# A change to a kernel

A Trainium2 kernel in raw Bass. Each change is traced through the code before it is run; then its result is given, and at the end why.

## The inputs

From the reference program:

~~~python
kernel_name = 'mk_sandwich_d1_jaxref_r8_de2e92'
_drawn_inputs = setup_inputs
def setup_inputs(seed: int=0):
    np.random.seed(seed)
    _w = jnp.asarray
    def _L0_attn_setup():
        import jax, jax.numpy as jnp
        import numpy as np
        DIM = 128
        HEADS = 16
        DIM_HEAD = 64
        SCALE = DIM_HEAD ** (-0.5)
        def _split_heads(t):
            b, n, _ = t.shape
            return t.reshape(b, n, HEADS, DIM_HEAD).transpose(0, 2, 1, 3)
        key = jax.random.key(seed)
        ks = jax.random.split(key, 7)
        init = lambda k, shape: jax.random.normal(k, shape, dtype=jnp.float32) * shape[0] ** (-0.5)
        return {'x': jax.random.normal(ks[0], (4, 512, DIM), dtype=jnp.float32), 'Wq': init(ks[1], (DIM, HEADS * DIM_HEAD)), 'Wk': init(ks[2], (DIM, HEADS * DIM_HEAD)), 'Wv': init(ks[3], (DIM, HEADS * DIM_HEAD)), 'Wg': init(ks[4], (DIM, HEADS * DIM_HEAD)), 'bg': jnp.zeros((HEADS * DIM_HEAD,), dtype=jnp.float32), 'Wo': init(ks[5], (HEADS * DIM_HEAD, DIM))}
    _L0_attn_in = _L0_attn_setup()
    def _L0_ffn_setup():
        import jax, jax.numpy as jnp
        import numpy as np
        DIM = 128
        def _reference_tuple_inner(x, W_r, W_k, W_v, mu_r, mu_k):
            B, T, C = x.shape
            x_prev = jnp.concatenate([jnp.zeros((B, 1, C), x.dtype), x[:, :-1, :]], axis=1)
            xr = mu_r * x + (1.0 - mu_r) * x_prev
            xk = mu_k * x + (1.0 - mu_k) * x_prev
            r = jax.nn.sigmoid(jnp.einsum('btc,dc->btd', xr, W_r))
            k = jnp.einsum('btc,dc->btd', xk, W_k)
            k_act = jnp.square(jax.nn.relu(k))
            out = r * jnp.einsum('btc,dc->btd', k_act, W_v)
            new_state = x[:, -1, :]
            return (out, new_state)
        key = jax.random.key(seed)
        ks = jax.random.split(key, 6)
        B, T, C = (8, 256, DIM)
        x = jax.random.normal(ks[0], (B, T, C), dtype=jnp.float32)
        s = 1.0 / np.sqrt(C)
        W_r = jax.random.uniform(ks[1], (C, C), jnp.float32, -s, s)
        W_k = jax.random.uniform(ks[2], (C, C), jnp.float32, -s, s)
        W_v = jax.random.uniform(ks[3], (C, C), jnp.float32, -s, s)
        mu_r = jax.random.uniform(ks[4], (C,), jnp.float32)
        mu_k = jax.random.uniform(ks[5], (C,), jnp.float32)
        return {'x': x, 'W_r': W_r, 'W_k': W_k, 'W_v': W_v, 'mu_r': mu_r, 'mu_k': mu_k}
    _L0_ffn_in = _L0_ffn_setup()
    _d = {'L0_attn_x': _L0_attn_in['x'], 'L0_attn_Wq': _L0_attn_in['Wq'], 'L0_attn_Wk': _L0_attn_in['Wk'], 'L0_attn_Wv': _L0_attn_in['Wv'], 'L0_attn_Wg': _L0_attn_in['Wg'], 'L0_attn_bg': _L0_attn_in['bg'], 'L0_attn_Wo': _L0_attn_in['Wo'], 'L0_ffn_W_r': _L0_ffn_in['W_r'], 'L0_ffn_W_k': _L0_ffn_in['W_k'], 'L0_ffn_W_v': _L0_ffn_in['W_v'], 'L0_ffn_mu_r': _L0_ffn_in['mu_r'], 'L0_ffn_mu_k': _L0_ffn_in['mu_k']}
    _x0 = _d['L0_attn_x']
    _d['L0_attn_x'] = jax.random.normal(jax.random.fold_in(jax.random.key(seed), 1), (8, 512, 128), dtype=_x0.dtype)
    del _x0
    return _d
def setup_inputs(seed=0):
    import zlib
    import numpy as np
    out = dict(_drawn_inputs(seed))
    spreads = {'L0_attn_bg': (0.0, 0.329)}
    factors = {}
    for name, (base, spread) in spreads.items():
        noise = np.random.default_rng([zlib.crc32(name.encode()), seed]).standard_normal(out[name].shape)
        drawn = base * np.exp(spread * noise) if base else spread * noise
        out[name] = jnp.asarray(drawn.astype(out[name].dtype))
    for name, factor in factors.items():
        out[name] = (out[name] * factor).astype(out[name].dtype)
    return out
~~~

## The kernel

This version passes the check below. Parts that the changes do not touch are left out, as marked.

~~~python
from contextlib import ExitStack
import numpy as np
import concourse.bass as bass
from concourse import mybir
F32 = mybir.dt.float32
F32R = mybir.dt.float32r
ACT = mybir.ActivationFunctionType
ALU = mybir.AluOpType
P = 128
B, T, C = 8, 512, 128
H, D = 16, 64
HD = H * D
NT = T // P
NC = HD // P
NK = NT * HD // T
HALF = 512
PAIRS = NC // 2
DW = 32
KVW = D + 2
YB = 4
RING = 4
A_LAG = 3
WO_LAG = 2
EPS = 1e-5
KV_SCALE = 0.5 * D ** -0.5
def constants():
    p = np.arange(P)
    ident = np.eye(P)
# ... lines 29 to 39 left out
def sandwich(nc, x, Wq, Wk, Wv, Wg, bg, Wo, W_r, W_k, W_v, mu_r, mu_k, consts, out):
    with ExitStack() as ctx:
        def sb(name, shape, dt=F32):
            return ctx.enter_context(nc.sbuf_tensor(name, shape, dt))
        def sem(name):
            return ctx.enter_context(nc.semaphore(name))
        bank = [ctx.enter_context(nc.psum_tensor(f"bank{i}", [P, HALF], F32)) for i in range(8)]
# ... lines 47 to 51 left out
        dbank = bank[6]
        sbank = bank[7]
        cst = sb("cst", [P, P + NC * P + NC * DW + 2 * H])
        ident = cst[:, 0:P]
# ... lines 56 to 63 left out
        wm_t = sb("wm_t", [P, 3, C])
        mu = sb("mu", [P, 2])
        x_in = sb("x_in", [P, NT, C])
        x_res = sb("x_res", [P, NT, C])
# ... lines 68 to 85 left out
        def rows(n):
            return tail[:, n, :].rearrange("p (t c) -> p t c", c=C)
        attn_t, dx, xr, xk, r_t = (tail[:, n, :] for n in range(5))
        n1, x1, x2n = (rows(n) for n in range(5, 8))
# ... lines 90 to 92 left out
        stats1, mv1, rstd1 = sb("stats1", [P, NT, 6]), sb("mv1", [P, NT, 6]), sb("rstd1", [P, NT])
        stats2, mv2, rstd2 = sb("stats2", [P, NT, 6]), sb("mv2", [P, NT, 6]), sb("rstd2", [P, NT])
        stats3, mv3, rstd3 = sb("stats3", [P, NT, 6]), sb("mv3", [P, NT, 6]), sb("rstd3", [P, NT])
        nmr2, nmr3 = sb("nmr2", [P, NT]), sb("nmr3", [P, NT])
        x2t = sb("x2t", [P, T + 1])
        k_relu, k_act, mix_t = sb("k_relu", [P, T]), sb("k_act", [P, T]), sb("mix_t", [P, T])
        n3, y_out = sb("n3", [P, NT, C]), sb("y_out", [P, NT, C])
        power = sb("power", [P, NT])
        minus1 = sb("minus1", [P, 1])
        ld_w = {n: sem(f"ld_w{n}") for n in "kqgvo"}
        ld_cst, ld_mix, ld_x, ld_res, st_out = (sem(n) for n in ("ld_cst", "ld_mix", "ld_x", "ld_res", "st_out"))
        fills, w_cent, w_hi_ready, w_lo_ready = sem("fills"), sem("w_cent"), sem("w_hi_ready"), sem("w_lo_ready")
        wk_ready = sem("wk_ready")
        sel_ready, wv_ready, wm_tr, wm_ready = sem("sel_ready"), sem("wv_ready"), sem("wm_tr"), sem("wm_ready")
        st0, var0, rs0, xn_ready = sem("st0"), sem("var0"), sem("rs0"), sem("xn_ready")
        xnhi_ready, xnlo_ready, xt_tr = sem("xnhi_ready"), sem("xnlo_ready"), sem("xt_tr")
        xthi_ready, xtlo_ready = sem("xthi_ready"), sem("xtlo_ready")
        yk_ready, yq_ready, yg_ready, zb_ready = sem("yk_ready"), sem("yq_ready"), sem("yg_ready"), sem("zb_ready")
        ek_ready, eq_ready, th_ready = sem("ek_ready"), sem("eq_ready"), sem("th_ready")
        k_ready, khi_ready, klo_ready, k_used = sem("k_ready"), sem("khi_ready"), sem("klo_ready"), sem("k_used")
        q_ready, ktx_ready, ktv_ready, kv_ready = sem("q_ready"), sem("ktx_ready"), sem("ktv_ready"), sem("kv_ready")
        ksum_ready, den_ready, den_out, den_tr = sem("ksum_ready"), sem("den_ready"), sem("den_out"), sem("den_tr")
        zt_step, zt_ready, z_tr = sem("zt_step"), sem("zt_ready"), sem("z_tr")
        z_ready, num_ready, gz_ready, o_ready = sem("z_ready"), sem("num_ready"), sem("gz_ready"), sem("o_ready")
        ohi_ready, olo_ready, o_used, at_ready = sem("ohi_ready"), sem("olo_ready"), sem("o_used"), sem("at_ready")
        attn_tr, st1, var1, rs1, n1_ready = sem("attn_tr"), sem("st1"), sem("var1"), sem("rs1"), sem("n1_ready")
        x1_ready, st2, var2, rs2, x2n_ready = sem("x1_ready"), sem("st2"), sem("var2"), sem("rs2"), sem("x2n_ready")
        x2_tr, x2t_ready, dx_ready = sem("x2_tr"), sem("x2t_ready"), sem("dx_ready")
        xr_ready, xk_ready, mr_ready, mk_ready = sem("xr_ready"), sem("xk_ready"), sem("mr_ready"), sem("mk_ready")
        rt_ready, relu_ready, kact_ready, mv_ready = sem("rt_ready"), sem("relu_ready"), sem("kact_ready"), sem("mv_ready")
        mix_ready, mix_tr, st3, var3 = sem("mix_ready"), sem("mix_tr"), sem("st3"), sem("var3")
        nmr2_ready = sem("nmr2_ready")
        rs3, nmr3_ready, n3_ready, y_ready = sem("rs3"), sem("nmr3_ready"), sem("n3_ready"), sem("y_ready")
        def need(eng, s, b, per, n):
            if isinstance(b, int) and b * per + n <= 0:
                return
            eng.wait_ge(s, b * per + n)
        x_v = x.rearrange("b (t p) c -> b p t c", p=P)
        out_v = out.rearrange("b (t p) c -> b p t c", p=P)
        block = ctx.enter_context(nc.Block())
        @block.sync
        def _(sp):
            def load_centred(n, w):
                sp.dma_start(w_f[n][0:112, :], w[0:112, :]).then_inc(ld_w[n], 16)
                sp.dma_start(w_f[n][112:127, :], w[112:127, :]).then_inc(ld_w[n], 16)
                last = w[C - 1:C, :]
                sp.dma_start(w_last[n][0:112, :], last.to_broadcast([112, HD])).then_inc(ld_w[n], 16)
                sp.dma_start(w_last[n][112:127, :], last.to_broadcast([15, HD])).then_inc(ld_w[n], 16)
            sp.dma_start(x_in[:, :, :], x_v[0]).then_inc(ld_x, 16)
            sp.wait_ge(fills, 1)
            load_centred("k", Wk)
            sp.dma_start(cst[:, :], consts).then_inc(ld_cst, 16)
            load_centred("q", Wq)
            load_centred("v", Wv)
            load_centred("g", Wg)
            sp.dma_start(w_f["g"][C - 1:C, :], bg.rearrange("(a n) -> a n", a=1)).then_inc(ld_w["g"], 16)
            sp.dma_start(wo_f.rearrange("p (j n) -> p j n", j=NC),
                         Wo.rearrange("(j p) n -> p j n", p=P)).then_inc(ld_w["o"], 16)
            for n, w in enumerate((W_r, W_k, W_v)):
                sp.dma_start(wm_raw[:, n, :], w).then_inc(ld_mix, 16)
            for n, m in enumerate((mu_r, mu_k)):
                sp.dma_start(mu[:, n:n + 1], m.rearrange("(c a) -> c a", a=1)).then_inc(ld_mix, 16)
            def body(b, one, two, ahead):
                if ahead:
                    need(sp, xn_ready, b, NT, NT)
                    sp.dma_start(x_in[:, :, :], x_v[b + 1]).then_inc(ld_x, 16)
                if one:
                    need(sp, x1_ready, b, 1, -1)
                    sp.dma_start(x_res[:, :, :], x_v[b - 1]).then_inc(ld_res, 16)
                if two:
                    need(sp, y_ready, b, 1, -1)
                    sp.dma_start(out_v[b - 2], y_out[:, :, :]).then_inc(st_out, 16)
            body(0, False, False, True)
            body(1, True, False, True)
            with sp.Fori(2, B - 1) as b:
                body(b, True, True, True)
            body(B - 1, True, True, False)
            body(B, True, True, False)
            sp.wait_ge(y_ready, B)
            sp.dma_start(out_v[B - 1], y_out[:, :, :]).then_inc(st_out, 16)
            sp.wait_ge(st_out, 16 * B)
        @block.tensor
        def _(pe):
            def split_matmul(dst, s_hi, s_lo, m_hi, m_lo, start=True, stop=True):
                pe.matmul(dst, s_hi, m_hi, start=start, stop=False)
                pe.matmul(dst, s_hi, m_lo, start=False, stop=False)
                return pe.matmul(dst, s_lo, m_hi, start=False, stop=stop)
            def transposes(src):
                for t in range(NT):
                    mm = pe.transpose(sbank[:, P * t:P * t + P], src(t), ident)
                return mm
            def transpose_x(b):
                need(pe, xn_ready, b, NT, NT)
                if isinstance(b, int) and b == 0:
                    pe.wait_ge(ld_cst, 16)
                transposes(lambda t: xn[:, t, :]).then_inc(xt_tr, 1)
            def project_k(b, i):
                t, half = i // 2, i % 2
                cols = slice(HALF * half, HALF * half + HALF)
# ... lines 192 to 215 left out
            def ktv(b, half):
                need(pe, ktx_ready, b, 2, half + 1)
                for pair in range(PAIRS * half, PAIRS * half + PAIRS):
                    for head in range(2):
                        h = 2 * pair + head
                        at = KVW * (pair % PAIRS)
                        mm = pe.matmul(abank[half][D * head:D * head + D, at:at + KVW],
                                       ktx[:, D * h:D * h + D], wv_aug[:, h, :], start=True, stop=True,
                                       tile_position=(0, D * head), skip_group_check=True)
                mm.then_inc(ktv_ready, 1)
            def project_q(b, c):
                if c < 2:
# ... lines 228 to 245 left out
            def denominators(b, half):
# ... lines 247 to 255 left out
                if half == 1:
                    mm.then_inc(den_ready, 1)
            def broadcast_z(b, c):
                if c == 0:
# ... lines 260 to 274 left out
            def project_out(b, c):
                if c == 0:
                    need(pe, z_ready, b, 1, 1)
                need(pe, ohi_ready, b, NC, c + 1)
                need(pe, olo_ready, b, NC, c + 1)
                rows = slice(P * c, P * c + P)
                split_matmul(dbank[:, :], w_hi["o"][:, rows], w_lo["o"][:, rows],
                             o_hi[:, c % RING, :], o_lo[:, c % RING, :],
                             start=c == 0, stop=c == NC - 1).then_inc(o_used, 1)
            def transpose_den(b):
                need(pe, den_out, b, 1, 1)
                for t in range(NT):
                    mm = pe.transpose(dbank[:, P * t:P * t + P], den[:, P * t:P * t + P], ident)
                mm.then_inc(den_tr, 1)
            def transpose_z(b):
                need(pe, zt_ready, b, 2, 2)
                for t in range(NT):
                    mm = pe.transpose(dbank[:, P * t:P * t + P], zt[:, t, :, :], ident)
                mm.then_inc(z_tr, 1)
            def tail_attn(b):
                need(pe, at_ready, b, 1, 1)
                need(pe, n3_ready, b, NT, 0)
                transposes(lambda t: attn_t[:, P * t:P * t + P]).then_inc(attn_tr, 1)
            def tail_x2(b, after):
                need(pe, x2n_ready, b, NT, NT)
                need(pe, xthi_ready, after, 1, 1)
                need(pe, xtlo_ready, after, 1, 1)
                transposes(lambda t: x2n[:, t, :]).then_inc(x2_tr, 1)
            def tail_r(b):
                need(pe, xr_ready, b, 1, 1)
                pe.matmul(sbank[:, :], wm_t[:, 0, :], xr, start=True, stop=True).then_inc(mr_ready, 1)
            def tail_k(b):
                need(pe, xk_ready, b, 1, 1)
                need(pe, rt_ready, b, 1, 1)
                pe.matmul(sbank[:, :], wm_t[:, 1, :], xk, start=True, stop=True).then_inc(mk_ready, 1)
            def tail_v(b):
                need(pe, kact_ready, b, 1, 1)
                pe.matmul(sbank[:, :], wm_t[:, 2, :], k_act[:, :], start=True, stop=True).then_inc(mv_ready, 1)
            def tail_mix(b):
                need(pe, mix_ready, b, 1, 1)
                transposes(lambda t: mix_t[:, P * t:P * t + P]).then_inc(mix_tr, 1)
            def outputs_and_k(b, main, one, two):
                for i in range(NK):
                    for c in ((0, 1), ())[i] if i < 2 else (i,):
                        if one:
                            broadcast_z(b - 1, c)
                            numerator(b - 1, c)
                    if main:
                        project_k(b, i)
                    if main and i >= A_LAG:
                        add_ktx(b, i - A_LAG)
                    if one and i >= WO_LAG:
                        project_out(b - 1, i - WO_LAG)
                    if two and i == 1:
                        tail_x2(b - 2, b - 1 if not main else b)
                    if two and i == 4:
                        tail_r(b - 2)
                    if two and i == 5:
                        tail_k(b - 2)
                    if two and i == 6:
                        tail_v(b - 2)
                    if two and i == 7:
                        tail_mix(b - 2)
            def q_and_gate(b, one, ahead):
# ... lines 339 to 363 left out
                for c in range(2, NC):
# ... lines 365 to 369 left out
                    if first and c == 2:
                        pe.wait_ge(ld_mix, 80)
                        for n in range(3):
                            mm = pe.transpose(sbank[:, C * n:C * n + C], wm_raw[:, n, :], ident)
                        mm.then_inc(wm_tr, 1)
                if first:
                    pe.wait_ge(wm_ready, 2)
# ... lines 377 to 379 left out
                if ahead:
                    if one:
                        need(pe, n1_ready, b, NT, 0)
                    transpose_x(b + 1)
            transpose_x(0)
            pe.wait_ge(wk_ready, 2)
            outputs_and_k(0, True, False, False)
            q_and_gate(0, False, True)
            outputs_and_k(1, True, True, False)
            q_and_gate(1, True, True)
            with pe.Fori(2, B - 1) as b:
                outputs_and_k(b, True, True, True)
                q_and_gate(b, True, True)
            outputs_and_k(B - 1, True, True, True)
            q_and_gate(B - 1, True, False)
            outputs_and_k(B, False, True, True)
            for c in range(NC - WO_LAG, NC):
                project_out(B - 1, c)
            tail_attn(B - 1)
            tail_x2(B - 1, B - 1)
            tail_r(B - 1)
            tail_k(B - 1)
            tail_v(B - 1)
            tail_mix(B - 1)
        @block.scalar
        def _(act):
            def split_x(b):
                need(act, xn_ready, b, NT, NT)
                need(act, k_used, b, NK, 0)
                act.activation(xn_hi[:, :, :], xn[:, :, :], ACT.Copy).then_inc(xnhi_ready, 1)
            def split_xt(b):
                need(act, xt_tr, b, 1, 1)
                need(act, yg_ready, b, NC, 0)
                act.activation(xt_hi[:, :], sbank[:, :], ACT.Copy).then_inc(xthi_ready, 1)
            def exp_k(b, i):
                need(act, yk_ready, b, NK, i + 1)
                if i < RING:
                    need(act, q_ready, b, NC, i + 1 - RING)
                else:
                    need(act, k_ready, b, NK, i + 1 - RING)
                act.activation(e[:, i % RING, :], kbank[i % 2][:, :], ACT.Exp,
                               bias=minus1[:, 0:1]).then_inc(ek_ready, 1)
            def round_k(b, i):
                need(act, k_ready, b, NK, i + 1)
                need(act, k_used, b, NK, i + 1 - RING)
                act.activation(k_hi[:, i % RING, :], k[:, i, :], ACT.Copy).then_inc(khi_ready, 1)
            def exp_q(b, c):
                need(act, yq_ready, b, NC, c + 1)
# ... lines 428 to 431 left out
                act.activation(e[:, c % RING, :], ybank[c % YB][:, :], ACT.Exp,
                               bias=minus1[:, 0:1]).then_inc(eq_ready, 1)
            def tanh_g(b, c):
                need(act, yg_ready, b, NC, c + 1)
                need(act, olo_ready, b, NC, c + 1 - NC)
                act.activation(th[:, c, :], ybank[c % YB][:, :], ACT.Tanh, scale=0.5).then_inc(th_ready, 1)
            def take_kv(b, half):
                need(act, ksum_ready, b, 2, half + 1)
# ... lines 440 to 442 left out
                for head in range(2):
                    d = slice(D * head, D * head + D)
                    act.activation(kv[d, pairs, d], src[d, :, 0:D], ACT.Copy, scale=KV_SCALE).then_inc(kv_ready, 1)
            def take_z(b):
                need(act, z_tr, b, 1, 1)
                need(act, zb_ready, b, NC, 0)
                act.activation(z[:, :], dbank[:, :], ACT.Copy).then_inc(z_ready, 1)
            def round_o(b, c):
                need(act, o_ready, b, NC, c + 1)
                need(act, o_used, b, NC, c + 1 - RING)
                act.activation(o_hi[:, c % RING, :], o[:, c, :], ACT.Copy).then_inc(ohi_ready, 1)
            def take_attn(b):
                need(act, o_used, b, NC, NC)
                need(act, attn_tr, b, 1, 0)
                act.activation(attn_t, dbank[:, :], ACT.Copy).then_inc(at_ready, 1)
            def take_x2(b):
                need(act, x2_tr, b, 1, 1)
                need(act, xk_ready, b, 1, 0)
                act.activation(x2t[:, 1:T + 1], sbank[:, :], ACT.Copy).then_inc(x2t_ready, 1)
            def take_r(b):
                need(act, mr_ready, b, 1, 1)
                need(act, mix_ready, b, 1, 0)
                act.activation(r_t, sbank[:, :], ACT.Tanh, scale=0.5).then_inc(rt_ready, 1)
            def take_k(b):
                need(act, mk_ready, b, 1, 1)
                act.activation(k_relu[:, :], sbank[:, :], ACT.Relu).then_inc(relu_ready, 1)
                need(act, relu_ready, b, 1, 1)
                need(act, mv_ready, b, 1, 0)
                act.activation(k_act[:, :], k_relu[:, :], ACT.Square).then_inc(kact_ready, 1)
            def norm_x1(b):
                need(act, nmr2_ready, b, 1, 1)
                need(act, x2_tr, b, 1, 0)
                for t in range(NT):
                    act.activation(x2n[:, t, :], x1[:, t, :], ACT.Identity,
                                   bias=nmr2[:, t:t + 1], scale=rstd2[:, t:t + 1]).then_inc(x2n_ready, 1)
            def norm3(b):
                need(act, nmr3_ready, b, 1, 1)
                need(act, y_ready, b, 1, 0)
                for t in range(NT):
                    act.activation(n3[:, t, :], sbank[:, P * t:P * t + P], ACT.Identity,
                                   bias=nmr3[:, t:t + 1], scale=rstd3[:, t:t + 1]).then_inc(n3_ready, 1)
            def round_w(n, src):
                act.activation(w_hi[n][:, :], src, ACT.Copy).then_inc(w_hi_ready, 1)
            def outputs_and_k(b, main, one, two):
                for i in range(NK):
                    if two and i == 2:
                        take_x2(b - 2)
                    if two and i == 5:
                        take_r(b - 2)
                    if two and i == 6:
                        take_k(b - 2)
                    if two and i == 0:
                        norm_x1(b - 2)
                    if one and i == 0:
                        round_o(b - 1, i)
                    if main and i == 0:
                        exp_k(b, 0)
                        exp_k(b, 1)
                    if main and i > 2:
                        exp_k(b, i)
                    if one and i > 0:
                        round_o(b - 1, i)
                    if main and i == 1:
                        exp_k(b, 2)
                    if main:
                        round_k(b, i)
            def q_and_gate(b, one, two, ahead):
                first = isinstance(b, int) and b == 0
                if first:
                    act.wait_ge(w_cent, 2)
                    round_w("q", w_f["q"])
                for c in range(NC):
                    exp_q(b, c)
                    if first and c == 2:
                        act.wait_ge(w_cent, 3)
                        round_w("g", w_f["g"])
                    if two and c == 3:
                        norm3(b - 2)
                    if one and c == 2:
                        take_attn(b - 1)
                for c in range(NC):
                    tanh_g(b, c)
                    if c == 1:
                        take_kv(b, 0)
                        take_kv(b, 1)
                    if first and c == 2:
                        act.wait_ge(ld_w["o"], 16)
                        round_w("o", wo_f)
                        act.wait_ge(wm_tr, 1)
                        act.activation(wm_t[:, 0:2, :], sbank[:, 0:2 * C].rearrange("p (n c) -> p n c", n=2),
                                       ACT.Copy).then_inc(wm_ready, 1)
                        act.activation(wm_t[:, 2, :], sbank[:, 2 * C:3 * C], ACT.Copy,
                                       scale=0.5).then_inc(wm_ready, 1)
                    if c == 6:
                        take_z(b)
                if ahead:
                    split_xt(b + 1)
                    split_x(b + 1)
            split_xt(0)
            split_x(0)
            outputs_and_k(0, True, False, False)
            q_and_gate(0, False, False, True)
            outputs_and_k(1, True, True, False)
            q_and_gate(1, True, False, True)
            with act.Fori(2, B - 1) as b:
                outputs_and_k(b, True, True, True)
                q_and_gate(b, True, True, True)
            outputs_and_k(B - 1, True, True, True)
            q_and_gate(B - 1, True, True, False)
            outputs_and_k(B, False, True, True)
            norm3(B - 2)
            take_attn(B - 1)
            norm_x1(B - 1)
            take_x2(B - 1)
            take_r(B - 1)
            take_k(B - 1)
            norm3(B - 1)
        @block.vector
        def _(dve):
            def moments(src, stats, mv, s_st, s_var, b):
                steps = NT + 5
                for t in range(NT):
                    dve.bn_stats(stats[:, t, :], src(t)).then_inc(s_st, 1)
                need(dve, s_st, b, steps, NT)
                dve.tensor_tensor(mv[:, :, 2], stats[:, :, 1], stats[:, :, 4], ALU.subtract).then_inc(s_st, 1)
                dve.tensor_tensor(mv[:, :, 3], stats[:, :, 1], stats[:, :, 4], ALU.add).then_inc(s_st, 1)
                dve.scalar_tensor_tensor(mv[:, :, 4], stats[:, :, 2], C * EPS, stats[:, :, 5],
                                         ALU.add, ALU.add).then_inc(s_st, 1)
                need(dve, s_st, b, steps, NT + 1)
                dve.scalar_tensor_tensor(mv[:, :, 5], mv[:, :, 2], 0.25, mv[:, :, 2],
                                         ALU.mult, ALU.mult).then_inc(s_st, 1)
                need(dve, s_st, b, steps, NT + 2)
                dve.tensor_scalar(mv[:, :, 0], mv[:, :, 3], 0.5, None, ALU.mult).then_inc(s_st, 1)
                need(dve, s_st, b, steps, NT + 4)
                dve.scalar_tensor_tensor(mv[:, :, 1], mv[:, :, 4], 1.0 / C, mv[:, :, 5],
                                         ALU.mult, ALU.add).then_inc(s_var, 1)
            def moments_x(b):
                need(dve, ld_x, b, 16, 16)
                need(dve, rs0, b, 1, 0)
                need(dve, xn_ready, b, NT, 0)
                moments(lambda t: x_in[:, t, :], stats0, mv0, st0, var0, b)
            def norm_x(b):
                need(dve, rs0, b, 1, 1)
                need(dve, xt_tr, b, 1, 0)
                need(dve, xnhi_ready, b, 1, 0)
                need(dve, xnlo_ready, b, 1, 0)
                for t in range(NT):
                    dve.tensor_scalar(xn[:, t, 0:C - 1], x_in[:, t, 0:C - 1], mv0[:, t, 0:1], rstd0[:, t:t + 1],
                                      ALU.subtract, ALU.mult).then_inc(xn_ready, 1)
            def rest_xt(b):
                need(dve, xthi_ready, b, 1, 1)
                dve.tensor_tensor(xt_lo[:, :], sbank[:, :], xt_hi[:, :].bitcast(F32), ALU.subtract).then_inc(xtlo_ready, 1)
            def elu_k(b, i):
                need(dve, ek_ready, b, NK, i + 1)
                need(dve, num_ready, b, NC, i + 1 - NC)
                dve.scalar_tensor_tensor(k[:, i, :], e[:, i % RING, :], 1.0, kbank[i % 2][:, :],
                                         ALU.min, ALU.max).then_inc(k_ready, 1)
# ... lines 600 to 604 left out
            def take_ktx(b, half):
                need(dve, k_used, b, NK, NK - 1 + half)
                need(dve, ktv_ready, b, 2, half - 1)
                dve.tensor_copy(ktx[:, HALF * half:HALF * half + HALF], abank[half][:, :]).then_inc(ktx_ready, 1)
            def take_ksum(b, half):
# ... lines 610 to 613 left out
                dve.tensor_tensor(ksum_w[:, pairs, :], src[:, :, D:D + 1].to_broadcast([P, PAIRS, DW]),
                                  denmask[:, PAIRS * half * DW:PAIRS * (half + 1) * DW]
                                  .rearrange("p (n w) -> p n w", w=DW), ALU.mult).then_inc(ksum_ready, 1)
            def take_den(b):
                need(dve, den_ready, b, 1, 1)
                need(dve, den_tr, b, 1, 0)
                dve.tensor_scalar(den[:, :], dbank[:, :], 1e-6, None, ALU.max).then_inc(den_out, 1)
            def reciprocals(b):
                need(dve, den_tr, b, 1, 1)
                src = dbank[:, :].rearrange("p (t g w) -> p t g w", t=NT, w=DW)
                dve.reciprocal(zt_f[:, :, :, :], src[:, :, :, 0:4]).then_inc(zt_step, 1)
                need(dve, zt_step, b, 2, 1)
                need(dve, z_tr, b, 1, 0)
# ... lines 627 to 629 left out
                dve.tensor_tensor(zt[:, :, :, 4:8], zt_f[:, :, :, :], zt_hi[:, :, :, :].bitcast(F32),
                                  ALU.subtract).then_inc(zt_ready, 1)
            def gate_z(b, c):
                need(dve, zb_ready, b, NC, c + 1)
                need(dve, th_ready, b, NC, c + 1)
                need(dve, o_ready, b, NC, c - 1)
                dve.scalar_tensor_tensor(gz[:, c % 2, :], th[:, c, :], 1.0, zbank[c][:, :],
                                         ALU.add, ALU.mult).then_inc(gz_ready, 1)
            def gate_numerator(b, c):
                need(dve, gz_ready, b, NC, c + 1)
                need(dve, num_ready, b, NC, c + 1)
                dve.tensor_tensor(o[:, c, :], gz[:, c % 2, :], numbank[c][:, :],
                                  ALU.mult).then_inc(o_ready, 1)
            def moments_attn(b):
                need(dve, attn_tr, b, 1, 1)
                need(dve, n1_ready, b, NT, 0)
                moments(lambda t: sbank[:, P * t:P * t + P], stats1, mv1, st1, var1, b)
            def norm_attn(b):
                need(dve, rs1, b, 1, 1)
                need(dve, x1_ready, b, 1, 0)
                for t in range(NT):
                    dve.tensor_scalar(n1[:, t, :], sbank[:, P * t:P * t + P], mv1[:, t, 0:1], rstd1[:, t:t + 1],
                                      ALU.subtract, ALU.mult).then_inc(n1_ready, 1)
            def moments_x1(b):
                need(dve, x1_ready, b, 1, 1)
                need(dve, x2n_ready, b, NT, 0)
                moments(lambda t: x1[:, t, :], stats2, mv2, st2, var2, b)
            def offsets_x1(b):
                need(dve, rs2, b, 1, 1)
                dve.scalar_tensor_tensor(nmr2[:, :], mv2[:, :, 0], -1.0, rstd2[:, :],
                                         ALU.mult, ALU.mult).then_inc(nmr2_ready, 1)
            def shift(b):
                need(dve, dx_ready, b, 1, 1)
                need(dve, mr_ready, b, 1, 0)
                dve.scalar_tensor_tensor(xr, dx, mu[:, 0:1], x2t[:, 0:T],
                                         ALU.mult, ALU.add).then_inc(xr_ready, 1)
                need(dve, mk_ready, b, 1, 0)
                dve.scalar_tensor_tensor(xk, dx, mu[:, 1:2], x2t[:, 0:T],
                                         ALU.mult, ALU.add).then_inc(xk_ready, 1)
            def mix(b):
                need(dve, mv_ready, b, 1, 1)
                need(dve, rt_ready, b, 1, 1)
                need(dve, mix_tr, b, 1, 0)
                dve.scalar_tensor_tensor(mix_t[:, :], r_t, 1.0, sbank[:, :],
                                         ALU.add, ALU.mult).then_inc(mix_ready, 1)
            def moments_mix(b):
                need(dve, mix_tr, b, 1, 1)
                need(dve, n3_ready, b, NT, 0)
                moments(lambda t: sbank[:, P * t:P * t + P], stats3, mv3, st3, var3, b)
            def offsets_mix(b):
                need(dve, rs3, b, 1, 1)
                dve.scalar_tensor_tensor(nmr3[:, :], mv3[:, :, 0], -1.0, rstd3[:, :],
                                         ALU.mult, ALU.mult).then_inc(nmr3_ready, 1)
            def centre(dst, src, last_rows, s):
                dve.tensor_tensor(dst, src, last_rows, ALU.subtract).then_inc(s, 1)
            def outputs_and_k(b, main, one, two, ahead):
                for i in range(NK):
                    if one and i == 0:
                        gate_z(b - 1, 0)
                    if two and i == 0:
                        offsets_x1(b - 2)
                    if main and i == 0:
                        rest_xt(b)
                    if one and i == 2:
                        gate_z(b - 1, 3)
                        gate_numerator(b - 1, 3)
                    if one and i > 3:
                        gate_z(b - 1, i)
                    if one and (i == 0 or i > 3):
                        gate_numerator(b - 1, i)
                    if one and i == 0:
                        gate_z(b - 1, 1)
                        gate_numerator(b - 1, 1)
                    if two and i == 7:
                        mix(b - 2)
                    if main:
                        elu_k(b, i)
                    if one and i == 0:
                        gate_z(b - 1, 2)
                        gate_numerator(b - 1, 2)
                    if two and i == 3:
                        shift(b - 2)
# ... lines 712 to 768 left out
            dve.wait_ge(ld_w["k"], 64)
            centre(w_f["k"], w_f["k"], w_last["k"], w_cent)
            dve.wait_ge(w_cent, 1)
            dve.tensor_copy(w_hi["k"][:, :], w_f["k"]).then_inc(wk_ready, 1)
            dve.wait_ge(wk_ready, 1)
            dve.tensor_tensor(w_lo["k"][:, :], w_f["k"], w_hi["k"][:, :].bitcast(F32), ALU.subtract).then_inc(wk_ready, 1)
            outputs_and_k(0, True, False, False, True)
            q_and_gate(0, False, False, True)
            outputs_and_k(1, True, True, False, True)
            q_and_gate(1, True, False, True)
            with dve.Fori(2, B - 1) as b:
                outputs_and_k(b, True, True, True, True)
                q_and_gate(b, True, True, True)
            outputs_and_k(B - 1, True, True, True, False)
            q_and_gate(B - 1, True, True, False)
            outputs_and_k(B, False, True, True, False)
            moments_mix(B - 2)
            offsets_mix(B - 2)
            moments_attn(B - 1)
            norm_attn(B - 1)
            moments_x1(B - 1)
            offsets_x1(B - 1)
            shift(B - 1)
            mix(B - 1)
            moments_mix(B - 1)
            offsets_mix(B - 1)
        @block.gpsimd
        def _(pool):
            def rsqrt(b, var_ready, mv, rstd, s, free=None):
                need(pool, var_ready, b, 1, 1)
                pool.tensor_tensor(rstd[:, :], mv[:, :, 1], power[:, :], ALU.pow).then_inc(s, 1)
            def split_x(b):
                need(pool, xnhi_ready, b, 1, 1)
                need(pool, k_used, b, NK, 0)
                pool.tensor_tensor(xn_lo[:, :, :], xn[:, :, :], xn_hi[:, :, :].bitcast(F32), ALU.subtract).then_inc(xnlo_ready, 1)
            def rest_k(b, i):
                need(pool, khi_ready, b, NK, i + 1)
                need(pool, k_used, b, NK, i + 1 - RING)
                pool.tensor_tensor(k_lo[:, i % RING, :], k[:, i, :],
                                   k_hi[:, i % RING, :].bitcast(F32), ALU.subtract).then_inc(klo_ready, 1)
            def rest_o(b, c):
                need(pool, ohi_ready, b, NC, c + 1)
                need(pool, o_used, b, NC, c + 1 - RING)
                pool.tensor_tensor(o_lo[:, c % RING, :], o[:, c, :],
                                   o_hi[:, c % RING, :].bitcast(F32), ALU.subtract).then_inc(olo_ready, 1)
            def residual1(b):
                need(pool, n1_ready, b, NT, NT)
                need(pool, ld_res, b, 16, 16)
                need(pool, y_ready, b, 1, 0)
                pool.tensor_tensor(x1[:, :, :], n1[:, :, :], x_res[:, :, :], ALU.add).then_inc(x1_ready, 1)
            def difference(b):
                need(pool, x2t_ready, b, 1, 1)
                need(pool, xk_ready, b, 1, 0)
                pool.tensor_tensor(dx, x2t[:, 1:T + 1], x2t[:, 0:T], ALU.subtract).then_inc(dx_ready, 1)
            def residual2(b):
                need(pool, n3_ready, b, NT, NT)
                need(pool, st_out, b, 16, 0)
                pool.tensor_tensor(y_out[:, :, :], n3[:, :, :], x1[:, :, :], ALU.add).then_inc(y_ready, 1)
            def rest_w(n, src, count):
                pool.wait_ge(w_hi_ready, count)
                pool.tensor_tensor(w_lo[n][:, :], src, w_hi[n][:, :].bitcast(F32), ALU.subtract).then_inc(w_lo_ready, 1)
            def outputs_and_k(b, main, one, two, ahead):
                for i in range(NK):
                    if main and i == 0:
                        split_x(b)
                    if two and i == 2:
                        difference(b - 2)
                    if one:
                        rest_o(b - 1, i)
                    if main:
                        rest_k(b, i)
            def q_and_gate(b, one, two, ahead):
                first = isinstance(b, int) and b == 0
                if ahead:
                    rsqrt(b + 1, var0, mv0, rstd0, rs0)
                if two:
                    rsqrt(b - 2, var3, mv3, rstd3, rs3)
                if first:
                    rest_w("q", w_f["q"], 1)
                if first:
                    rest_w("g", w_f["g"], 2)
                    rest_w("o", wo_f, 3)
                if two:
                    residual2(b - 2)
                if one:
                    rsqrt(b - 1, var1, mv1, rstd1, rs1)
                    residual1(b - 1)
                    rsqrt(b - 1, var2, mv2, rstd2, rs2)
            pool.wait_ge(fills, 1)
            rsqrt(0, var0, mv0, rstd0, rs0)
            outputs_and_k(0, True, False, False, True)
            q_and_gate(0, False, False, True)
            outputs_and_k(1, True, True, False, True)
            q_and_gate(1, True, False, True)
            with pool.Fori(2, B - 1) as b:
                outputs_and_k(b, True, True, True, True)
                q_and_gate(b, True, True, True)
            outputs_and_k(B - 1, True, True, True, False)
            q_and_gate(B - 1, True, True, False)
            outputs_and_k(B, False, True, True, False)
            rsqrt(B - 2, var3, mv3, rstd3, rs3)
            residual2(B - 2)
            rsqrt(B - 1, var1, mv1, rstd1, rs1)
            residual1(B - 1)
            rsqrt(B - 1, var2, mv2, rstd2, rs2)
            difference(B - 1)
            rsqrt(B - 1, var3, mv3, rstd3, rs3)
            residual2(B - 1)
_INS = ['L0_attn_x', 'L0_attn_Wq', 'L0_attn_Wk', 'L0_attn_Wv', 'L0_attn_Wg', 'L0_attn_bg', 'L0_attn_Wo',
        'L0_ffn_W_r', 'L0_ffn_W_k', 'L0_ffn_W_v', 'L0_ffn_mu_r', 'L0_ffn_mu_k']
def kernel(**inputs):
    import concourse.bacc as _bacc
    from concourse.bass_utils import run_bass_kernel_spmd as _run
    nc = _bacc.Bacc("TRN2", target_bir_lowering=False, num_devices=1)
    arrays = {f"in_{n}_dram": np.ascontiguousarray(inputs[n]) for n in _INS}
    arrays["in_consts_dram"] = constants()
    args = [nc.dram_tensor(n, a.shape, mybir.dt.from_np(a.dtype), kind="ExternalInput").ap()
            for n, a in arrays.items()]
    args.append(nc.dram_tensor("out_0_dram", (B, T, C), F32, kind="ExternalOutput").ap())
    sandwich(nc, *args)
    r = _run(nc, [arrays], core_ids=[0])
    return r.results[0]["out_0_dram"]
~~~

## The check

Each version is built for the chip and then run in the instruction-level simulator with its race detector on. The run must end, and the outputs must be finite and agree with the reference within bounds. A version can fail by a data race, a semaphore race, a deadlock, NaN or inf, wrong values, a read of memory that it has not written, or a refusal by the build. The simulator fills memory that was never written with NaN and refuses most reads of bytes that still belong to an earlier tile.

## Change 1, to the kernel above

~~~diff
--- before.py
+++ after.py
@@ -120,6 +120,9 @@
         x2_tr, x2t_ready, dx_ready = sem("x2_tr"), sem("x2t_ready"), sem("dx_ready")
         xr_ready, xk_ready, mr_ready, mk_ready = sem("xr_ready"), sem("xk_ready"), sem("mr_ready"), sem("mk_ready")
         rt_ready, relu_ready, kact_ready, mv_ready = sem("rt_ready"), sem("relu_ready"), sem("kact_ready"), sem("mv_ready")
+        last = {n: sem(f"last_{n}") for n in (
+            "attn", "attn_tr", "stats", "var", "rstd", "n1", "x1", "x2n", "x2_tr", "x2t", "dx", "xr", "xk",
+            "mr", "mk", "r", "relu", "kact", "mv", "mix", "mix_tr", "offsets", "n3", "y")}
         mix_ready, mix_tr, st3, var3 = sem("mix_ready"), sem("mix_tr"), sem("st3"), sem("var3")
         nmr2_ready = sem("nmr2_ready")
         rs3, nmr3_ready, n3_ready, y_ready = sem("rs3"), sem("nmr3_ready"), sem("n3_ready"), sem("y_ready")
@@ -127,6 +130,10 @@
             if isinstance(b, int) and b * per + n <= 0:
                 return
             eng.wait_ge(s, b * per + n)
+        def tiles(h):
+            return slice(NT // 2 * h, NT // 2 * (h + 1))
+        def tokens(h):
+            return slice(T // 2 * h, T // 2 * (h + 1))
         x_v = x.rearrange("b (t p) c -> b p t c", p=P)
         out_v = out.rearrange("b (t p) c -> b p t c", p=P)
         block = ctx.enter_context(nc.Block())
@@ -168,9 +175,10 @@
                 body(b, True, True, True)
             body(B - 1, True, True, False)
             body(B, True, True, False)
-            sp.wait_ge(y_ready, B)
-            sp.dma_start(out_v[B - 1], y_out[:, :, :]).then_inc(st_out, 16)
-            sp.wait_ge(st_out, 16 * B)
+            for h in range(2):
+                sp.wait_ge(last["y"], h + 1)
+                sp.dma_start(out_v[B - 1][:, tiles(h), :], y_out[:, tiles(h), :]).then_inc(st_out, 16)
+            sp.wait_ge(st_out, 16 * (B + 1))
         @block.tensor
         def _(pe):
             def split_matmul(dst, s_hi, s_lo, m_hi, m_lo, start=True, stop=True):
@@ -395,12 +403,29 @@
             outputs_and_k(B, False, True, True)
             for c in range(NC - WO_LAG, NC):
                 project_out(B - 1, c)
-            tail_attn(B - 1)
-            tail_x2(B - 1, B - 1)
-            tail_r(B - 1)
-            tail_k(B - 1)
-            tail_v(B - 1)
-            tail_mix(B - 1)
+            def transposes_half(dst, src, h, s):
+                for t in range(NT)[tiles(h)]:
+                    mm = pe.transpose(dst[:, P * t:P * t + P], src(t), ident)
+                mm.then_inc(s, 1)
+            def product_half(dst, n, src, h, s):
+                pe.matmul(dst[:, tokens(h)], wm_t[:, n, :], src[:, tokens(h)], start=True, stop=True).then_inc(s, 1)
+            for h in range(2):
+                pe.wait_ge(last["attn"], h + 1)
+                transposes_half(bank[0], lambda t: attn_t[:, P * t:P * t + P], h, last["attn_tr"])
+            for h in range(2):
+                pe.wait_ge(last["x2n"], h + 1)
+                transposes_half(bank[1], lambda t: x2n[:, t, :], h, last["x2_tr"])
+            for h in range(2):
+                pe.wait_ge(last["xk"], h + 1)
+                product_half(bank[5], 1, xk, h, last["mk"])
+                pe.wait_ge(last["xr"], h + 1)
+                product_half(bank[4], 0, xr, h, last["mr"])
+            for h in range(2):
+                pe.wait_ge(last["kact"], h + 1)
+                product_half(bank[2], 2, k_act, h, last["mv"])
+            for h in range(2):
+                pe.wait_ge(last["mix"], h + 1)
+                transposes_half(bank[3], lambda t: mix_t[:, P * t:P * t + P], h, last["mix_tr"])
         @block.scalar
         def _(act):
             def split_x(b):
@@ -550,31 +575,47 @@
             outputs_and_k(B - 1, True, True, True)
             q_and_gate(B - 1, True, True, False)
             outputs_and_k(B, False, True, True)
+            act.wait_ge(o_used, B * NC)
+            act.wait_ge(attn_tr, B - 1)
+            for h in range(2):
+                act.activation(attn_t[:, tokens(h)], dbank[:, tokens(h)], ACT.Copy).then_inc(last["attn"], 1)
             norm3(B - 2)
-            take_attn(B - 1)
-            norm_x1(B - 1)
-            take_x2(B - 1)
-            take_r(B - 1)
-            take_k(B - 1)
-            norm3(B - 1)
+            act.wait_ge(xk_ready, B - 1)
+            for h in range(2):
+                act.wait_ge(last["x2_tr"], h + 1)
+                act.activation(x2t[:, T // 2 * h + 1:T // 2 * (h + 1) + 1], bank[1][:, tokens(h)],
+                               ACT.Copy).then_inc(last["x2t"], 1)
+            act.wait_ge(mix_ready, B - 1)
+            for h in range(2):
+                act.wait_ge(last["mk"], h + 1)
+                act.activation(k_relu[:, tokens(h)], bank[5][:, tokens(h)], ACT.Relu).then_inc(last["relu"], 1)
+                act.wait_ge(last["mr"], h + 1)
+                act.activation(r_t[:, tokens(h)], bank[4][:, tokens(h)], ACT.Tanh, scale=0.5).then_inc(last["r"], 1)
+            act.wait_ge(y_ready, B - 1)
+            for h in range(2):
+                act.wait_ge(last["offsets"], h + 1)
+                for t in range(NT)[tiles(h)]:
+                    act.activation(n3[:, t, :], bank[3][:, P * t:P * t + P], ACT.Identity,
+                                   bias=nmr3[:, t:t + 1], scale=rstd3[:, t:t + 1]).then_inc(last["n3"], 1)
         @block.vector
         def _(dve):
-            def moments(src, stats, mv, s_st, s_var, b):
-                steps = NT + 5
-                for t in range(NT):
+            def moments(src, stats, mv, s_st, s_var, b, n=slice(0, NT)):
+                count = n.stop - n.start
+                steps = count + 5
+                for t in range(n.start, n.stop):
                     dve.bn_stats(stats[:, t, :], src(t)).then_inc(s_st, 1)
-                need(dve, s_st, b, steps, NT)
-                dve.tensor_tensor(mv[:, :, 2], stats[:, :, 1], stats[:, :, 4], ALU.subtract).then_inc(s_st, 1)
-                dve.tensor_tensor(mv[:, :, 3], stats[:, :, 1], stats[:, :, 4], ALU.add).then_inc(s_st, 1)
-                dve.scalar_tensor_tensor(mv[:, :, 4], stats[:, :, 2], C * EPS, stats[:, :, 5],
+                need(dve, s_st, b, steps, count)
+                dve.tensor_tensor(mv[:, n, 2], stats[:, n, 1], stats[:, n, 4], ALU.subtract).then_inc(s_st, 1)
+                dve.tensor_tensor(mv[:, n, 3], stats[:, n, 1], stats[:, n, 4], ALU.add).then_inc(s_st, 1)
+                dve.scalar_tensor_tensor(mv[:, n, 4], stats[:, n, 2], C * EPS, stats[:, n, 5],
                                          ALU.add, ALU.add).then_inc(s_st, 1)
-                need(dve, s_st, b, steps, NT + 1)
-                dve.scalar_tensor_tensor(mv[:, :, 5], mv[:, :, 2], 0.25, mv[:, :, 2],
+                need(dve, s_st, b, steps, count + 1)
+                dve.scalar_tensor_tensor(mv[:, n, 5], mv[:, n, 2], 0.25, mv[:, n, 2],
                                          ALU.mult, ALU.mult).then_inc(s_st, 1)
-                need(dve, s_st, b, steps, NT + 2)
-                dve.tensor_scalar(mv[:, :, 0], mv[:, :, 3], 0.5, None, ALU.mult).then_inc(s_st, 1)
-                need(dve, s_st, b, steps, NT + 4)
-                dve.scalar_tensor_tensor(mv[:, :, 1], mv[:, :, 4], 1.0 / C, mv[:, :, 5],
+                need(dve, s_st, b, steps, count + 2)
+                dve.tensor_scalar(mv[:, n, 0], mv[:, n, 3], 0.5, None, ALU.mult).then_inc(s_st, 1)
+                need(dve, s_st, b, steps, count + 4)
+                dve.scalar_tensor_tensor(mv[:, n, 1], mv[:, n, 4], 1.0 / C, mv[:, n, 5],
                                          ALU.mult, ALU.add).then_inc(s_var, 1)
             def moments_x(b):
                 need(dve, ld_x, b, 16, 16)
@@ -784,14 +825,66 @@
             outputs_and_k(B, False, True, True, False)
             moments_mix(B - 2)
             offsets_mix(B - 2)
-            moments_attn(B - 1)
-            norm_attn(B - 1)
-            moments_x1(B - 1)
-            offsets_x1(B - 1)
-            shift(B - 1)
-            mix(B - 1)
-            moments_mix(B - 1)
-            offsets_mix(B - 1)
+            for h in range(2):
+                dve.wait_ge(last["attn_tr"], h + 1)
+                moments(lambda t: bank[0][:, P * t:P * t + P], stats1, mv1, last["stats"], last["var"], h, tiles(h))
+            dve.wait_ge(x1_ready, B - 1)
+            dve.wait_ge(y_ready, B - 1)
+            dve.wait_ge(ld_res, 16 * B)
+            for h in range(2):
+                dve.wait_ge(last["rstd"], 1 + h)
+                for t in range(NT)[tiles(h)]:
+                    step = dve.tensor_scalar(n1[:, t, :], bank[0][:, P * t:P * t + P], mv1[:, t, 0:1],
+                                             rstd1[:, t:t + 1], ALU.subtract, ALU.mult)
+                step.then_inc(last["n1"], 1)
+                dve.wait_ge(last["n1"], h + 1)
+                dve.tensor_tensor(x1[:, tiles(h), :], n1[:, tiles(h), :], x_res[:, tiles(h), :],
+                                  ALU.add).then_inc(last["x1"], 1)
+            for h in range(2):
+                dve.wait_ge(last["x1"], h + 1)
+                moments(lambda t: x1[:, t, :], stats2, mv2, last["stats"], last["var"], 2 + h, tiles(h))
+            dve.wait_ge(x2_tr, B - 1)
+            for h in range(2):
+                dve.wait_ge(last["rstd"], 3 + h)
+                for t in range(NT)[tiles(h)]:
+                    step = dve.tensor_scalar(x2n[:, t, :], x1[:, t, :], mv2[:, t, 0:1], rstd2[:, t:t + 1],
+                                             ALU.subtract, ALU.mult)
+                step.then_inc(last["x2n"], 1)
+            dve.wait_ge(mk_ready, B - 1)
+            for h in range(2):
+                prev = x2t[:, tokens(h)]
+                dve.wait_ge(last["x2t"], h + 1)
+                dve.tensor_tensor(dx[:, tokens(h)], x2t[:, T // 2 * h + 1:T // 2 * (h + 1) + 1], prev,
+                                  ALU.subtract).then_inc(last["dx"], 1)
+                dve.wait_ge(last["dx"], h + 1)
+                dve.scalar_tensor_tensor(xk[:, tokens(h)], dx[:, tokens(h)], mu[:, 1:2], prev,
+                                         ALU.mult, ALU.add).then_inc(last["xk"], 1)
+                dve.scalar_tensor_tensor(xr[:, tokens(h)], dx[:, tokens(h)], mu[:, 0:1], prev,
+                                         ALU.mult, ALU.add).then_inc(last["xr"], 1)
+            dve.wait_ge(mv_ready, B - 1)
+            for h in range(2):
+                dve.wait_ge(last["relu"], h + 1)
+                dve.tensor_tensor(k_act[:, tokens(h)], k_relu[:, tokens(h)], bank[5][:, tokens(h)],
+                                  ALU.mult).then_inc(last["kact"], 1)
+            dve.wait_ge(mix_tr, B - 1)
+            for h in range(2):
+                dve.wait_ge(last["mv"], h + 1)
+                dve.wait_ge(last["r"], h + 1)
+                dve.scalar_tensor_tensor(mix_t[:, tokens(h)], r_t[:, tokens(h)], 1.0, bank[2][:, tokens(h)],
+                                         ALU.add, ALU.mult).then_inc(last["mix"], 1)
+            for h in range(2):
+                dve.wait_ge(last["mix_tr"], h + 1)
+                moments(lambda t: bank[3][:, P * t:P * t + P], stats3, mv3, last["stats"], last["var"], 4 + h, tiles(h))
+            dve.wait_ge(n3_ready, (B - 1) * NT)
+            for h in range(2):
+                dve.wait_ge(last["rstd"], 5 + h)
+                dve.scalar_tensor_tensor(nmr3[:, tiles(h)], mv3[:, tiles(h), 0], -1.0, rstd3[:, tiles(h)],
+                                         ALU.mult, ALU.mult).then_inc(last["offsets"], 1)
+            dve.wait_ge(st_out, 16 * (B - 1))
+            for h in range(2):
+                dve.wait_ge(last["n3"], 2 * h + 2)
+                dve.tensor_tensor(y_out[:, tiles(h), :], n3[:, tiles(h), :], x1[:, tiles(h), :],
+                                  ALU.add).then_inc(last["y"], 1)
         @block.gpsimd
         def _(pool):
             def rsqrt(b, var_ready, mv, rstd, s, free=None):
@@ -868,12 +961,14 @@
             outputs_and_k(B, False, True, True, False)
             rsqrt(B - 2, var3, mv3, rstd3, rs3)
             residual2(B - 2)
-            rsqrt(B - 1, var1, mv1, rstd1, rs1)
-            residual1(B - 1)
-            rsqrt(B - 1, var2, mv2, rstd2, rs2)
-            difference(B - 1)
-            rsqrt(B - 1, var3, mv3, rstd3, rs3)
-            residual2(B - 1)
+            pool.wait_ge(n1_ready, (B - 1) * NT)
+            pool.wait_ge(x2n_ready, (B - 1) * NT)
+            pool.wait_ge(n3_ready, (B - 1) * NT)
+            for i, (mv, rstd) in enumerate(((mv1, rstd1), (mv2, rstd2), (mv3, rstd3))):
+                for h in range(2):
+                    pool.wait_ge(last["var"], 2 * i + h + 1)
+                    pool.tensor_tensor(rstd[:, tiles(h)], mv[:, tiles(h), 1], power[:, tiles(h)],
+                                       ALU.pow).then_inc(last["rstd"], 1)
 _INS = ['L0_attn_x', 'L0_attn_Wq', 'L0_attn_Wk', 'L0_attn_Wv', 'L0_attn_Wg', 'L0_attn_bg', 'L0_attn_Wo',
         'L0_ffn_W_r', 'L0_ffn_W_k', 'L0_ffn_W_v', 'L0_ffn_mu_r', 'L0_ffn_mu_k']
 def kernel(**inputs):
~~~

### Trace

1. Hunks in order.
 - Names: a dict `last` of 24 semaphores.
 - Helpers `tiles(h)` (tiles 0-1 or 2-3) and `tokens(h)` (columns 0-255 or 256-511).
 - SP: the last store becomes two half stores; the final wait becomes `16 * (B + 1)`.
 - PE: the six `tail_*(B - 1)` calls become half-width work in `bank[0]` to `bank[5]`.
 - ACT: the last batch's take/norm calls become halves; `norm_x1` and the Square go away.
 - DVE: `moments` takes a slice `n`; the last batch is rewritten in halves and takes over the residuals, `dx`, `x2n` and `k_act`.
 - Pool: the last batch keeps only six half-width `pow` instructions.

2. Names and semaphore count. `load_centred` assigns its own local `last`, so the dict is not disturbed there. The listed semaphores before the change come to 88; 24 more gives 112. The Trainium skill gives 256 per core, of which some are reserved, so there is likely room.

3. Store counts. `body` stores batches 0 to 6, which is 7 x 16 = 112. Two halves add 32, giving 144 = 16 x 9, the new final wait. DVE's `dve.wait_ge(st_out, 16 * (B - 1))` asks 112; the half stores cannot feed it early, since they wait on `last["y"]`, incremented after that wait. `y_ready` now ends at 7; the largest wait on it is `B - 1` = 7. Closed.

4. `moments` with a slice. Per call: 2 `bn_stats`, 3 combining operations, 1 square, 1 mean, so 7 increments of `last["stats"]`; `steps = count + 5` = 7. For b = 0 the waits are 2, 3, 4, 6. For b = 5 they are 37, 38, 39, 41 after a base of 35. With NT = 4 the old values return: steps 9, waits 4, 5, 6, 8. `last["var"]` reaches 1 to 6, matching Pool's `2 * i + h + 1`; `last["rstd"]` is read as 1+h, 3+h, 5+h. Counts agree.

5. Do Pool's writes of `rstd` overrun old readers? Pool waits `n1_ready` 28 (DVE reads of `rstd1`), `x2n_ready` 28 (ACT reads of `rstd2`, with `offsets_x1` earlier through `nmr2_ready`), and `n3_ready` 28 (`rstd3`). All three totals are reached for batch B-2 without the new tail. Closed.

6. SBUF reuse.
 - `attn_t` is written after `attn_tr` 7.
 - `n1` and `x1` are written after `x1_ready` 7 and `y_ready` 7; `x_res` after `ld_res` 128, eight loads of 16.
 - `x2n` after `x2_tr` 7.
 - `x2t` after `xk_ready` 7, which follows both the shift and the difference.
 - `xk` and `xr` after `mk_ready` 7; `k_act` after `mv_ready` 7; `mix_t` after `mix_tr` 7; `r_t` after `mix_ready` 7.
 - `n3` after `y_ready` 7; `nmr3` after `n3_ready` 28.
 
 Half 1 of `dx` reads `x2t` column 256, written by ACT's half 0, whose range is columns 1 to 256. All have a closing wait.

7. Values. `k_relu * bank[5]` is relu(k) times k, the square of relu(k). `x2n` by subtract and multiply equals the former Identity form. The `k_relu * bank[5]` product has one PSUM input, and the Trainium skill's PSUM page allows VectorE at most one. Values hold.

8. Deadlock? The chain is `attn`, `attn_tr`, `var`, `rstd`, `x1`, `x2n`, `x2_tr`, `x2t`, `xk`/`xr`, `mk`/`mr`, `relu`, `kact`, `mv`, `mix`, `mix_tr`, `offsets`, `n3`, `y`. PE takes xk, xr per half, and ACT takes mk, mr per half in the same order. ACT's `norm3(B - 2)` sits after the attn copies and needs DVE's `offsets_mix(B - 2)`, which precedes DVE's new loops. No cycle.

9. Are banks 0 to 5 free when reused? `kbank`, `ybank`, `abank`, `zbank` and `numbank` are laid out in unprinted lines. The first new write waits on `last["attn"]`, which follows `o_used` 64; that follows `ohi_ready`/`olo_ready`, then every `o_ready`, then every `gate_z` and `gate_numerator`. Earlier uses of those banks feed these. The old contents are done.

10. Do two engines meet within one of the new banks? `bank[0]` is one 2 KiB bank shared by both halves. PE: `wait attn >= 1`, transposes into columns 0-255, `attn_tr` = 1; then `wait attn >= 2`, transposes into columns 256-511, `attn_tr` = 2. DVE: `dve.wait_ge(last["attn_tr"], h + 1)` with h = 0 passes at 1, and `bn_stats` reads columns 0-127 and 128-255 of `bank[0]`. What orders PE's second pair after that read? Its only wait is on `last["attn"]`, incremented by ACT from `dbank`; ACT does not wait for DVE between the two halves. Nothing orders them the other way either, since DVE asks only for 1. So PE writes and DVE reads one bank on the same partitions with no order.

11. Does disjointness of columns excuse it? The Trainium skill's PSUM page says it does not: a TensorE write with a VectorE read in one bank and quadrant collides whichever columns are touched, and has to be guarded by bank. Timing does not save it: ACT's second half copy runs while PE transposes the first half, so PE's second half is ready at about the time DVE starts reading.

12. The same shape recurs.
 - `bank[1]`: ACT copies columns 0-255 at `x2_tr` 1 while PE may write 256-511 at `x2n` 2.
 - `bank[5]`: ACT's Relu of half 0 beside PE's product of half 1, which waits only for `xk` 2. Also DVE's `k_act` half 0 after `relu` 1 beside ACT's Relu of half 1, which waits only for `mk` 2; that is two readers in one bank, which the same page also counts.
 - `bank[4]`, `bank[2]` and `bank[3]` follow the same pattern.

 Elsewhere the code keeps the whole bank in turn: `take_kv` waits on `ksum_ready`, although it uses none of DVE's result, and `tail_x2` waits for `xtlo_ready`.

13. Does half 1's `start=True` harm half 0? It clears written-bits of the bank, not data, and every product is a single matmul. Values are untouched.

14. Weighing. Counts, values, SBUF reuse and the wait graph close. The remaining fault is the half-bank pipelining, first met at `bank[0]`: PE's second pair of transposes against DVE's `bn_stats`. The check names a PSUM bank conflict among data races, so a race report is the likely first failure. The doubt is whether the detector judges by bank or by bytes; by bytes, the halves are disjoint and the version would pass.

Verdict before the run: it fails with a data race (chance of passing: 38 in 100).

### Result

The version failed with a data race.

~~~text
PsumBankConflict: PSUM bank conflict (core 0): DVE READ(bank0) and the earlier PE WRITE(bank0) both use PSUM bank 0, partitions 0-31, and nothing orders them: the earlier instruction is PE instruction #1488 and engine DVE is only synchronized with PE instructions through #1486.
Prior Instruction I-1347 :  PE Matmult out=[dt.float32@bank0_set+384:[[512, 128], [1, 128]]] in=[dt.float32@cst_set:[[1440, 128], [1, 128]], dt.float32@tail_set+384:[[4096, 128], [1, 128]]] start_tensor_calc=True stop_tensor_calc=True is_transpose=True tile_size=(128, 128) tile_position=(0, 0)  update:S[last_attn_tr]++1
Current Instruction I-3030 : DVE BNStats wait:S[last_attn_tr]>=1 out=[dt.float32@stats1_set:[[24, 128], [1, 6]]] in=[dt.float32@bank0_set:[[512, 128], [1, 128]]]  update:S[last_stats]++1
~~~

## Trying a fix

Steps 10 and 12 found this. DVE's `bn_stats`, released at `last_attn_tr` >= 1, is synchronized with PE only through #1486, while PE #1488 writes `bank[0]` from column 384. The shared bank needs splitting: one bank per half, at all six stages.

~~~diff
--- before.py
+++ after.py
@@ -412,19 +412,19 @@
             for h in range(2):
                 pe.wait_ge(last["attn"], h + 1)
-                transposes_half(bank[0], lambda t: attn_t[:, P * t:P * t + P], h, last["attn_tr"])
+                transposes_half(bank[h], lambda t: attn_t[:, P * t:P * t + P], h, last["attn_tr"])
             for h in range(2):
                 pe.wait_ge(last["x2n"], h + 1)
-                transposes_half(bank[1], lambda t: x2n[:, t, :], h, last["x2_tr"])
+                transposes_half(bank[2 + h], lambda t: x2n[:, t, :], h, last["x2_tr"])
             for h in range(2):
                 pe.wait_ge(last["xk"], h + 1)
-                product_half(bank[5], 1, xk, h, last["mk"])
+                product_half(bank[4 + h], 1, xk, h, last["mk"])
                 pe.wait_ge(last["xr"], h + 1)
-                product_half(bank[4], 0, xr, h, last["mr"])
+                product_half(bank[h], 0, xr, h, last["mr"])
             for h in range(2):
                 pe.wait_ge(last["kact"], h + 1)
-                product_half(bank[2], 2, k_act, h, last["mv"])
+                product_half(bank[2 + h], 2, k_act, h, last["mv"])
             for h in range(2):
                 pe.wait_ge(last["mix"], h + 1)
-                transposes_half(bank[3], lambda t: mix_t[:, P * t:P * t + P], h, last["mix_tr"])
+                transposes_half(bank[4 + h], lambda t: mix_t[:, P * t:P * t + P], h, last["mix_tr"])
         @block.scalar
         def _(act):
@@ -584,17 +584,17 @@
             for h in range(2):
                 act.wait_ge(last["x2_tr"], h + 1)
-                act.activation(x2t[:, T // 2 * h + 1:T // 2 * (h + 1) + 1], bank[1][:, tokens(h)],
+                act.activation(x2t[:, T // 2 * h + 1:T // 2 * (h + 1) + 1], bank[2 + h][:, tokens(h)],
                                ACT.Copy).then_inc(last["x2t"], 1)
             act.wait_ge(mix_ready, B - 1)
             for h in range(2):
                 act.wait_ge(last["mk"], h + 1)
-                act.activation(k_relu[:, tokens(h)], bank[5][:, tokens(h)], ACT.Relu).then_inc(last["relu"], 1)
+                act.activation(k_relu[:, tokens(h)], bank[4 + h][:, tokens(h)], ACT.Relu).then_inc(last["relu"], 1)
                 act.wait_ge(last["mr"], h + 1)
-                act.activation(r_t[:, tokens(h)], bank[4][:, tokens(h)], ACT.Tanh, scale=0.5).then_inc(last["r"], 1)
+                act.activation(r_t[:, tokens(h)], bank[h][:, tokens(h)], ACT.Tanh, scale=0.5).then_inc(last["r"], 1)
             act.wait_ge(y_ready, B - 1)
             for h in range(2):
                 act.wait_ge(last["offsets"], h + 1)
                 for t in range(NT)[tiles(h)]:
-                    act.activation(n3[:, t, :], bank[3][:, P * t:P * t + P], ACT.Identity,
+                    act.activation(n3[:, t, :], bank[4 + h][:, P * t:P * t + P], ACT.Identity,
                                    bias=nmr3[:, t:t + 1], scale=rstd3[:, t:t + 1]).then_inc(last["n3"], 1)
         @block.vector
@@ -828,5 +828,5 @@
             for h in range(2):
                 dve.wait_ge(last["attn_tr"], h + 1)
-                moments(lambda t: bank[0][:, P * t:P * t + P], stats1, mv1, last["stats"], last["var"], h, tiles(h))
+                moments(lambda t: bank[h][:, P * t:P * t + P], stats1, mv1, last["stats"], last["var"], h, tiles(h))
             dve.wait_ge(x1_ready, B - 1)
             dve.wait_ge(y_ready, B - 1)
@@ -835,5 +835,5 @@
                 dve.wait_ge(last["rstd"], 1 + h)
                 for t in range(NT)[tiles(h)]:
-                    step = dve.tensor_scalar(n1[:, t, :], bank[0][:, P * t:P * t + P], mv1[:, t, 0:1],
+                    step = dve.tensor_scalar(n1[:, t, :], bank[h][:, P * t:P * t + P], mv1[:, t, 0:1],
                                              rstd1[:, t:t + 1], ALU.subtract, ALU.mult)
                 step.then_inc(last["n1"], 1)
@@ -865,5 +865,5 @@
             for h in range(2):
                 dve.wait_ge(last["relu"], h + 1)
-                dve.tensor_tensor(k_act[:, tokens(h)], k_relu[:, tokens(h)], bank[5][:, tokens(h)],
+                dve.tensor_tensor(k_act[:, tokens(h)], k_relu[:, tokens(h)], bank[4 + h][:, tokens(h)],
                                   ALU.mult).then_inc(last["kact"], 1)
             dve.wait_ge(mix_tr, B - 1)
@@ -871,9 +871,9 @@
                 dve.wait_ge(last["mv"], h + 1)
                 dve.wait_ge(last["r"], h + 1)
-                dve.scalar_tensor_tensor(mix_t[:, tokens(h)], r_t[:, tokens(h)], 1.0, bank[2][:, tokens(h)],
+                dve.scalar_tensor_tensor(mix_t[:, tokens(h)], r_t[:, tokens(h)], 1.0, bank[2 + h][:, tokens(h)],
                                          ALU.add, ALU.mult).then_inc(last["mix"], 1)
             for h in range(2):
                 dve.wait_ge(last["mix_tr"], h + 1)
-                moments(lambda t: bank[3][:, P * t:P * t + P], stats3, mv3, last["stats"], last["var"], 4 + h, tiles(h))
+                moments(lambda t: bank[4 + h][:, P * t:P * t + P], stats3, mv3, last["stats"], last["var"], 4 + h, tiles(h))
             dve.wait_ge(n3_ready, (B - 1) * NT)
             for h in range(2):
~~~

No two halves of one stage share a bank, and no count changes. Each pair is reused once: banks 0-1 after PE's wait for `x2n` 2, banks 2-3 and 4-5 after its waits for `xk` 2 and `kact` 2, which follow the last readers. The remaining risk is an older tenant of banks 0 to 5 in unprinted lines, or an SBUF race that the bank conflict hid; the waits through `o_used` 64 make the former unlikely. Chance of passing: 88 in 100.

The patched version passed the check.

The pass confirms the per-bank reading: with one bank per half at all six stages, the detector is quiet. It was not run on a chip. The patch cures the fault, adds no wait and gives up no half-width overlap. That banks 0 to 5 have no older tenant left rests partly on unprinted lines, as the forecast grants. The six stages were tested only together, so none is proven alone.

## Why change 1 failed

The deciding rule comes from the message and from the PSUM page that step 11 cites: accesses by two engines are guarded by bank and quadrant, not by address.

In the kernel before, `tail_attn` put one increment behind all four transposes, and `moments_attn` waited for it.

By that page a chip raises an error and colliding readers mostly get wrong data if the two overlap in time; this was not run.

The trace in hindsight. Step 10 decided it: it names the very pair of the message, bank and semaphore value included. One sentence of step 14 is false: it says that the check names a PSUM bank conflict among data races, but the check as printed names only a data race, and it is the result that counts the conflict as one. The recounts hold: 88 + 24 = 112 semaphores, 112 + 32 = 144 on `st_out`, waits 37, 38, 39, 41 in `moments`, 28 for Pool.

The result settles step 14's doubt: the checker judges by bank, since columns 0-127 and 384-511 do not meet. The further pairs of step 12 were not reached by the failing run; the patched version has none of them, because each half has its own bank.

Step 9 leans on bank lists that are left out, and step 12's remark on `take_kv` on a function printed only in part. Step 11's timing is an estimate, not run.

To carry over. When a full-width PSUM step is split into halves that run as a pipeline, check for each bank that the accesses of any two engines to one quadrant of it, reads included, are ordered one way or the other; disjoint columns of one bank do not separate two engines.
